# A change to a kernel

A Trainium2 kernel in raw Bass for eight cores. Each change is traced through the code before it is run; then its result is given, and at the end why.

## The inputs

The reference program's inputs, by name, type and shape, before any split over the cores:

~~~text
x: float32 [32, 64, 256]
ctx_2048: float32 [32, 64, 256]
itok_BxS_0_1023: int32 [32, 64]
g_xattn: float32 [4]
g_ffn: float32 [4]
L0_xattn_ln_w: float32 [256]
L0_xattn_ln_b: float32 [256]
L0_xattn_wq: float32 [2048, 256]
L0_xattn_wq_scale: float32 []
L0_xattn_q_in_scale: float32 [256]
L0_xattn_wqx: float32 [2048, 256]
L0_xattn_wqx_scale: float32 []
L0_xattn_qx_in_scale: float32 [256]
L0_xattn_wk: float32 [1024, 256]
L0_xattn_wk_scale: float32 []
L0_xattn_k_in_scale: float32 [256]
L0_xattn_wv: float32 [1024, 256]
L0_xattn_wv_scale: float32 []
L0_xattn_v_in_scale: float32 [256]
L0_xattn_w_kv_x: float32 [2048, 256]
L0_xattn_qln_w: float32 [128]
L0_xattn_qln_b: float32 [128]
L0_xattn_kln_w: float32 [128]
L0_xattn_kln_b: float32 [128]
L0_xattn_qxln_w: float32 [128]
L0_xattn_qxln_b: float32 [128]
L0_xattn_kxln_w: float32 [128]
L0_xattn_kxln_b: float32 [128]
L0_xattn_wproj: float32 [256, 4096]
L0_xattn_proj_w_scale: float32 []
L0_xattn_proj_in_scale: float32 []
L0_xattn_proj_smooth: float32 [4096]
L0_ffn_gate_w: float32 [32, 256]
L0_ffn_wg: float32 [32, 256, 176]
L0_ffn_wu: float32 [32, 256, 176]
L0_ffn_wd: float32 [32, 176, 256]
L0_ffn_swg: float32 [256, 352]
L0_ffn_swu: float32 [256, 352]
L0_ffn_swd: float32 [352, 256]
L1_xattn_q_w: float32 [256, 256]
L1_xattn_q_b: float32 [256]
L1_xattn_k_w: float32 [256, 256]
L1_xattn_k_b: float32 [256]
L1_xattn_v_w: float32 [256, 256]
L1_xattn_v_b: float32 [256]
L1_xattn_k_img_w: float32 [256, 256]
L1_xattn_k_img_b: float32 [256]
L1_xattn_v_img_w: float32 [256, 256]
L1_xattn_v_img_b: float32 [256]
L1_xattn_o_w: float32 [256, 256]
L1_xattn_o_b: float32 [256]
L1_xattn_norm_q_w: float32 [256]
L1_xattn_norm_k_w: float32 [256]
L1_xattn_norm_k_img_w: float32 [256]
L1_ffn_W_up: float32 [1024, 256]
L1_ffn_W_gate: float32 [1024, 256]
L1_ffn_W_down: float32 [256, 1024]
L2_xattn_Wq: float32 [256, 256]
L2_xattn_bq: float32 [256]
L2_xattn_Wkv: float32 [256, 512]
L2_xattn_bkv: float32 [512]
L2_xattn_Wp: float32 [256, 256]
L2_xattn_bp: float32 [256]
L2_ffn_gate_w: float32 [1024, 256]
L2_ffn_gate_b: float32 [1024]
L2_ffn_val_w: float32 [1024, 256]
L2_ffn_val_b: float32 [1024]
L2_ffn_out_w: float32 [256, 1024]
L2_ffn_out_b: float32 [256]
L3_xattn_W_kvc: float32 [256, 64]
L3_xattn_W_dq: float32 [256, 96]
L3_xattn_W_uq: float32 [96, 2048]
L3_xattn_W_qr: float32 [96, 1024]
L3_xattn_W_uk: float32 [64, 2048]
L3_xattn_W_kr: float32 [64, 64]
L3_xattn_W_uv: float32 [64, 2048]
L3_xattn_W_o: float32 [2048, 256]
L3_ffn_w_gate: float32 [1024, 256]
L3_ffn_w_up: float32 [1024, 256]
L3_ffn_w_down: float32 [256, 1024]
~~~

## The kernel

This version passes the check below. Parts that the changes do not touch are left out, as marked.

~~~python
import numpy as np
from contextlib import ExitStack
import concourse.bass as bass
from concourse import mybir
F32 = mybir.dt.float32
# ... lines 6 to 11 stand in the diff
AX = mybir.AxisListType
P = 128
CORES = 8
B_ALL, S, D = 32, 64, 256
B = B_ALL // CORES
T = B * S
NT = T // P
T_KEYS = B_ALL * S
NT_KEYS = T_KEYS // P
KD = D // P
BPT = P // S
# ... lines 23 to 34 left out
    def sb(self, name, shape, dt=F32):
        return self.ctx.enter_context(self.nc.sbuf_tensor(f"{self.name}_{name}", shape, dt))
    def ps(self, name, shape, dt=F32):
        return self.ctx.enter_context(self.nc.psum_tensor(f"{self.name}_{name}", shape, dt))
    def sem(self, name):
        s = self.sem_ctx.enter_context(self.nc.semaphore(f"{self.name}_{name}"))
        self.sems.append(s)
        return s
# ... lines 43 to 52 left out
class Steps:
    def __init__(self, eng, sem, first=0):
        self.eng, self.sem, self.first, self.count = eng, sem, first, 0
    def __call__(self, ins):
        self.count += 1
        ins.then_inc(self.sem, 1)
        self.eng.wait_ge(self.sem, self.first + self.count)
def tile_cols(n, size=P):
    return slice(n * size, (n + 1) * size)
SMALL = (("ln_w", KD), ("ln_b", KD), ("s_in", 4 * KD), ("w_s", 4), ("smooth", 32), ("proj", 2), ("head_ln", 8), ("gates", 8), ("l1x_gain", 2 * KD))
def small_columns(name):
    names = [n for n, _ in SMALL]
    first = sum(width for _, width in SMALL[:names.index(name)])
    return slice(first, first + SMALL[names.index(name)][1])
# ... lines 67 to 74 left out
ROPE = 64
def rope_table():
    half = ROPE // 2
# ... lines 78 to 115 left out
def in_turn(steps, order, units):
    furthest, nearest = (f(ahead for _, ahead, *_ in order) for f in (max, min))
    for m in range(-furthest, units - nearest):
        for name, ahead, *part in order:
            if 0 <= m + ahead < units:
                steps[name](m + ahead, *part)
L0_TENSOR_ORDER = (("turn_normal", 1), ("project", 2, 1), ("turn_probs", 0), ("score", 1), ("mix", 0), ("out", -1), ("project", 3, 0))
L0_SCALAR_ORDER = (("turned", 1), ("copy_probs", 0), ("normals", 2, 0), ("exp", 1), ("normals", 2, 1), ("scale_out", 0))
L0_VECTOR_ORDER = (("count", 2, 0), ("quantise", -1), ("shifts", 2, 0), ("count", 2, 1), ("soft", 1), ("shifts", 2, 1), ("norm_probs", 1))
def l0_xattn(nc, a, env):
    HD = P
    NG, BLOCKS = a["l0_w"].shape[0], a["l0_w"].shape[3]
    HP = (BLOCKS - 4) // 2
    SCALE = float(1.0 / np.sqrt(HD))
    X, HT, CT, ident = env.X, env.HT, env.CT, env.ident
    NORMS = HP + 1
    UNITS = NG * NT
# ... lines 133 to 135 left out
    with ExitStack() as hold:
        sb = lambda name, shape, dt=F32: hold.enter_context(nc.sbuf_tensor(f"l0x_{name}", shape, dt))
# ... lines 138 to 148 left out
        with Stage(nc, "l0x") as st:
            first, second = RowNorm(st, "first"), RowNorm(st, "second")
# ... lines 151 to 164 left out
            top, total, tinv = (st.sb(s, [P, 2 * BPT]) for s in ("top", "total", "tinv"))
# ... lines 166 to 172 left out
            ps_o = ps[:, 5:5 + BPT, 2 * P:2 * P + 2 * HP * S].rearrange("p b (c s) -> p b c s", s=S)
            ps_y = ps[:, 7, :].rearrange("p (n d) -> p n d", d=D)
            ps_h = ps[:, 7, :].rearrange("p (k n t) -> p k n t", k=KD, n=NT)
            names = ("ab_made", "counted", "aggregated", "prob_step", "var_made", "rstd_made", "shift_made", "normal_made", "n_turned", "qk_copied",
                     "scores_made", "soft_step", "exp_made", "probs_made", "p_turned", "p_copied", "o_made", "o_scaled", "y_step", "cat_made", "y_made", "added")
# ... lines 178 to 181 left out
            with st.block() as block:
                @block.sync
                def _(sp):
# ... lines 185 to 191 left out
                    sp.dma_start(CT[:, :, T:T_KEYS], ctxT[:, :, T:T_KEYS]).then_inc(rest_loaded, 16)
# ... lines 193 to 197 left out
                def _(pool):
# ... lines 199 to 207 left out
                    first.power(nc, env, pool)
                    second.power(nc, env, pool)
                    for m in range(UNITS):
# ... lines 211 to 214 left out
                def _(pe):
# ... lines 216 to 254 left out
                    def mix(m):
                        pe.wait_ge(g("p_copied"), m + 1)
                        for att in range(2):
                            for b in range(BPT):
                                rows = slice(b * S, (b + 1) * S)
                                ins = mm(ps_o[:, b, att * HP:(att + 1) * HP, :], value[rows, m % VALUES, att, :], pT[rows, att, :], start=True, stop=True)
                        ins.then_inc(g("o_made"), 1)
                    def out(m):
                        grp, n = divmod(m, NT)
                        pe.wait_ge(g("cat_made"), m + 1)
                        for c in range(2 * HP):
                            ins = mm(ps_y[:, n, :], cat[:, m % DEPTH, c, :], p_buf[:, grp % RING, c, :], start=(m == 0 and c == 0),
                                     stop=(m == UNITS - 1 and c == 2 * HP - 1))
# ... lines 268 to 274 left out
                    in_turn({"project": project, "turn_normal": turn_normal, "score": score, "turn_probs": turn_probs, "mix": mix, "out": out}, L0_TENSOR_ORDER, UNITS)
                @block.scalar
                def _(act):
                    def normals(m, att):
                        act.wait_ge(g("shift_made"), 2 * m + att + 1)
                        if att == 0 and m >= DEPTH:
                            act.wait_ge(g("n_turned"), m - DEPTH + 1)
                        for c in range(NORMS):
                            j = att * NORMS + c
                            ins = nc.scalar.activation(normal[:, m % DEPTH, j, :], ps_ab[:, att, c, :], ACT.Identity, scale=rstd[:, j:j + 1], bias=shift[:, j:j + 1])
                        if att == 0 and m >= VALUES:
                            act.wait_ge(g("o_made"), m - VALUES + 1)
                        ins = nc.scalar.copy(value[:, m % VALUES, att, :], ps_ab[:, att, HP + 1, :])
                        ins.then_inc(g("normal_made"), 1)
                    def turned(m):
                        act.wait_ge(g("n_turned"), m + 1)
                        act.wait_ge(g("scores_made"), m)
                        for att in range(2):
                            w = ln[:, 2 * att, :]
                            nc.scalar.activation(qT[:, att], ps_n[:, 3 * att:3 * att + HP, :].rearrange("p h (b s) -> p b h s", b=BPT), ACT.Identity,
                                                 scale=w[:, 0:1], bias=w[:, 1:2])
                            w = ln[:, 2 * att + 1, :]
                            ins = nc.scalar.activation(kT[:, att, :], ps_n[:, 3 * att + HP, :], ACT.Identity, scale=w[:, 0:1], bias=w[:, 1:2])
                        ins.then_inc(g("qk_copied"), 1)
                    def exp(m):
                        act.wait_ge(g("soft_step"), 2 * m + 2)
                        nc.scalar.activation(scores[:], scores[:], ACT.Exp, scale=SCALE).then_inc(g("exp_made"), 1)
# ... lines 302 to 304 left out
                    def scale_out(m):
                        act.wait_ge(g("o_made"), m + 1)
                        act.wait_ge(g("cat_made"), m)
                        for c in range(2 * HP):
                            ins = nc.scalar.activation(y[:, c, :].rearrange("p (b s) -> p b s", s=S), ps_o[:, :, c, :], ACT.Copy,
                                                       scale=inv_smooth[:, c // HP, m // NT, c % HP:c % HP + 1])
# ... lines 311 to 321 left out
                    for k in range(KD):
                        nc.scalar.activation(HT[:, k, :], ps_h[:, k].rearrange("p n t -> p (n t)"), ACT.Identity,
                                             scale=ln_w[:, k:k + 1], bias=ln_b[:, k:k + 1]).then_inc(HT_made, 1)
                    act.wait_ge(HT_made, KD)
                    act.wait_ge(scales_made, 1)
                    def scale_in(j):
                        for k in range(KD):
                            nc.scalar.activation(x_in[:, j, k, :], HT[:, k, :], ACT.Copy, scale=inv[:, j, k:k + 1]).then_inc(x_scaled, 1)
                    scale_in(0)
                    for j in range(len(LIN)):
# ... lines 332 to 334 left out
                        for k in range(KD):
                            nc.scalar.activation(xs[:, j, k, :], x_in[:, j, k, :], ACT.Copy, scale=s_out[:, j, k:k + 1]).then_inc(xs_made, 1)
                    in_turn({"normals": normals, "turned": turned, "exp": exp, "copy_probs": copy_probs, "scale_out": scale_out}, L0_SCALAR_ORDER, UNITS)
                @block.vector
                def _(dve):
# ... lines 340 to 350 left out
                    def shifts(m, att):
# ... lines 352 to 354 left out
                        nc.vector.scalar_tensor_tensor(out=shift[:, of(att)], in0=mv[:, of(att), 0], scalar=-1.0, in1=rstd[:, of(att)],
                                                       op0=ALU.mult, op1=ALU.mult).then_inc(g("shift_made"), 1)
# ... lines 357 to 362 left out
                    def norm_probs(m):
                        dve.wait_ge(g("exp_made"), m + 1)
                        link = Steps(dve, g("prob_step"), 2 * m)
                        flat = lambda v: v.rearrange("p a b t -> p (a b) t")
                        link(nc.vector.tensor_reduce(total[:], flat(scores[:]), AX.X, ALU.add))
                        link(nc.vector.reciprocal(tinv[:], total[:]))
# ... lines 369 to 379 left out
                    first.count(nc, dve, X)
                    for n in range(NT):
                        first.apply(nc, dve, h[:, n, :], X, n).then_inc(h_made, 1)
# ... lines 383 to 398 left out
                    in_turn({"count": count, "shifts": shifts, "soft": soft, "norm_probs": norm_probs, "quantise": quantise}, L0_VECTOR_ORDER, UNITS)
                    dve.wait_ge(g("y_made"), UNITS)
# ... lines 401 to 411 left out
def mx_limits(nc, link, low, hi, lo, largest):
    link(nc.vector.tensor_scalar(low, low, 0.25, 2.0 ** -126, ALU.mult, ALU.max))
    nc.vector.tensor_scalar(hi, low, largest, None, ALU.mult)
    nc.vector.tensor_scalar(lo, low, -largest, None, ALU.mult)
def mx_round(nc, link, x, work, shared, limits, out, fraction, largest):
# ... lines 417 to 422 left out
    mx_limits(nc, link, low, hi, lo, largest)
    link(nc.vector.tensor_tensor(split(work), split(work), wide(low), ALU.max))
    link(nc.vector.scalar_tensor_tensor(out=x, in0=work, scalar=c, in1=x, op0=ALU.mult, op1=ALU.add))
    link(nc.vector.scalar_tensor_tensor(out=out, in0=work, scalar=-c, in1=x, op0=ALU.mult, op1=ALU.add))
# ... lines 427 to 432 left out
LEAST = 1e-8
V_CHUNK = 512
V_CHUNKS = KD * T_KEYS // V_CHUNK
MX_WIDE = 1024
SUM_PIECES = 8
# ... lines 438 to 444 left out
TURNS = sorted([(first + 7 + half, "v", 2 * o + half) for o, first in enumerate(ROUND_VALUES_AT) for half in range(2)]
# ... lines 446 to 448 left out
class Ahead:
    def __init__(self, nc, a, env, sb):
        self.nc, self.a, self.env = nc, a, env
        self.w_v, self.w_k, self.k_bias, self.v_bias = sb("w_v", [P, KD, D]), sb("w_k", [P, KD, D]), sb("k_bias", [P, D]), sb("v_bias", [P, KD])
        self.stage = sb("stage", [P, 4, T_KEYS])
        self.rounded, self.mx = sb("rounded", [P, T_KEYS], BF16), sb("mx", [P, MX_WIDE], BF16)
# ... lines 455 to 458 left out
        self.junk = sb("junk", [P, SUM_PIECES, T_KEYS // SUM_PIECES], BF16)
        self.shifts = sb("shifts", [P, 2])
        self.sums, self.inv = sb("w_sums", [P, SUM_PIECES, 6]), sb("w_inv", [P, 6])
        names = ("v_loaded", "k_loaded", "cleared", "l1f_loaded", "l2f_loaded0", "l2f_loaded1", "l2f_loaded2", "mx_loaded0", "mx_loaded1", "mx_loaded2", "summed", "totalled", "gamma_step",
                 "scaled", "ternary0", "ternary1", "ternary2", "ternary3", "ternary4", "ternary5", "whole", "v_made", "v_copied", "v_step", "v_shifted", "v_clipped", "v_rounded",
                 "k_made", "k_read", "k_step", "parts_made", "mx_step", "mx_made", "turned", "copied")
        self.sem = {name: env.sem(f"ahead_{name}") for name in names}
# ... lines 466 to 472 left out
    def load(self, sp):
        a, g, env = self.a, self.sem, self.env
        H = a["l1f_downT"].shape[0]
        for j, w in enumerate(("up", "gate")):
            sp.dma_start(env.l1f_up[:, :, j * H:(j + 1) * H], a[f"l1f_{w}T"].rearrange("(k p) h -> p k h", p=P)).then_inc(g["l1f_loaded"], 16)
# ... lines 478 to 489 left out
    def sync(self, sp, b):
# ... lines 491 to 494 left out
        for j, at in enumerate(L2F_LOADS_AT):
            if b == at:
                if j < 2:
                    sp.wait_ge(g["v_rounded"], 2 * (j + 1))
                else:
                    sp.wait_ge(g["whole"], 8)
# ... lines 501 to 534 left out
    TOTALS = ((0, 3), (3, 5), (5, 6))
    def total(self, pe, i):
        first, last = self.TOTALS[i]
        pe.wait_ge(self.sem["summed"], 2 * last)
# ... lines 539 to 543 left out
    def turn(self, pe, kind, i):
# ... lines 545 to 557 left out
        ins.then_inc(g["turned"], 1)
# ... lines 559 to 567 left out
        for o, first in enumerate(ROUND_VALUES_AT):
# ... lines 569 to 579 left out
    def shift_values(self, act, o, half):
# ... lines 581 to 584 left out
        self.nc.scalar.activation(v, v, ACT.Identity, scale=self.v_inv[:, o:o + 1], bias=self.shifts[:, 0:1]).then_inc(self.sem["v_shifted"], 1)
    def whole_values(self, act, o, half):
        act.wait_ge(self.sem["v_clipped"], o + 1)
        if o > 0:
            act.wait_ge(self.sem["turned"], TURN["v", 1] + 1)
# ... lines 590 to 592 left out
        env, j = self.env, i
# ... lines 594 to 600 left out
    def round_ternary(self, act, j, step, half):
# ... lines 602 to 605 left out
        if step == 0:
            act.wait_ge(g["scaled"], 1 + (j >= 3) + (j == 5))
            self.nc.scalar.activation(w, w, ACT.Copy, scale=self.inv[:, j:j + 1]).then_inc(g[f"ternary{j}"], 1)
# ... lines 609 to 612 left out
        else:
            act.wait_ge(g[f"ternary{j}"], half + 3)
            self.nc.scalar.activation(out, w, ACT.Sign, bias=self.shifts[:, 1:2]).then_inc(g["whole"], 1)
    def magnitude(self, act, j, step):
# ... lines 617 to 619 left out
        each, width = SUM_PIECES // w.shape[1], w.shape[1] * w.shape[2] // SUM_PIECES
        act.wait_ge(g["summed"], 2 * j + step)
# ... lines 622 to 624 left out
        ins.then_inc(g["summed"], 1)
    def copy(self, act, kind, i):
        env = self.env
        act.wait_ge(self.sem["turned"], TURN[kind, i] + 1)
# ... lines 629 to 641 left out
        for o, first in enumerate(ROUND_VALUES_AT):
# ... lines 643 to 652 left out
    def scale(self, dve, i):
        g, env = self.sem, self.env
        first, last = self.TOTALS[i]
# ... lines 656 to 659 left out
        add, floor = (1e-8, 0.0) if i == 0 else (0.0, 1e-5)
        link = Steps(dve, g["gamma_step"], 2 * i)
        link(self.nc.vector.tensor_scalar(gamma, self.ps[:, 1, 0:last - first], 1.0 / count, add, ALU.mult, ALU.add))
        link(self.nc.vector.tensor_scalar(gamma, gamma, floor, None, ALU.max))
        self.nc.vector.reciprocal(self.inv[:, first:last], gamma).then_inc(g["scaled"], 1)
    def round_values(self, dve, o, part):
        g, ts = self.sem, self.nc.vector.tensor_scalar
        s, i = self.env.v_scale[:, o:o + 1], self.v_inv[:, o:o + 1]
        link = Steps(dve, g["v_step"], 5 * o + min(part, 2))
        if part < 2:
            dve.wait_ge(g["v_copied"], (o + 1) * T_KEYS // V_CHUNK)
# ... lines 671 to 680 left out
    def round_keys(self, dve, u, part):
        g, nc = self.sem, self.nc
        tt, ts = nc.vector.tensor_tensor, nc.vector.tensor_scalar
        link = Steps(dve, g["k_step"], sum(self.K_LINKS) * u + sum(self.K_LINKS[:part]))
# ... lines 685 to 701 left out
        elif part == 2:
# ... lines 703 to 705 left out
            else:
                dve.wait_ge(g["turned"], TURN["k", NT * u - 1] + 1)
# ... lines 708 to 714 left out
    def round_mx(self, dve, i, part):
# ... lines 716 to 720 left out
        link = Steps(dve, g["mx_step"], sum(self.MX_LINKS) * i + sum(self.MX_LINKS[:part]))
# ... lines 722 to 735 left out
        else:
            if i > 0:
                dve.wait_ge(g["turned"], TURN["mx", i - 1] + 1)
            nc.vector.tensor_tensor(split(self.mx[:]), split(x), least, ALU.max).then_inc(g["mx_made"], 1)
def l0_ffn(nc, a, env):
    E = a["l0f_gateT"].shape[1]
    TOTAL = a["l0f_down"].shape[0]
    ROUTED = TOTAL - a["L0_ffn_swd"].shape[0]
    TOP = 6
    GROUP = 2
# ... lines 746 to 750 left out
    PARTS, SLOT = 3, E
    rows = [min(P, TOTAL - b * P) for b in range(NB)]
    X, HT, ident, identb = env.X, env.HT, env.ident, env.identb
    with ExitStack() as hold:
        sb = lambda name, shape, dt=F32: hold.enter_context(nc.sbuf_tensor(f"l0f_{name}", shape, dt))
# ... lines 756 to 759 left out
        def load_weights(sp, i):
            first, last = i * GROUP * P, min((i + 1) * GROUP * P, TOTAL)
            sp.dma_start(up[:, i % RING, :, 0:last - first], a["l0f_up"][:, :, first:last]).then_inc(loaded[i % RING], 16)
            full = (last - first) // P
            if full:
                sp.dma_start(down[:, i % RING, 0:full, :], a["l0f_down"][first:first + full * P, :].rearrange("(r p) d -> p r d", p=P)).then_inc(loaded[i % RING], 16)
            if first + full * P < last:
                sp.dma_start(down[0:last - first - full * P, i % RING, full, :], a["l0f_down"][first + full * P:last, :]).then_inc(loaded[i % RING], 16)
# ... lines 768 to 770 left out
        with Stage(nc, "l0f_route") as st:
# ... lines 772 to 777 left out
            top, total, inv, more = (st.sb(s, [P, NT]) for s in ("top", "total", "inv", "more"))
# ... lines 779 to 781 left out
            gate_loaded, h_made, x_turned, x_copied, l_made, step, exp_made, found, one_made, parts_made, turned, copied = (st.sem(s) for s in names)
            wide = lambda v: v.unsqueeze(2).to_broadcast([P, NT, E])
            with st.block() as block:
# ... lines 785 to 796 left out
                def _(pe):
# ... lines 798 to 817 left out
                    ins.then_inc(turned, 1)
                @block.scalar
                def _(act):
# ... lines 821 to 827 left out
                    nc.scalar.activation(p[:], p[:], ACT.Exp).then_inc(exp_made, 1)
                    for i in LOTS[2]:
                        ahead.copy_values(act, ps_values, i)
                    act.wait_ge(turned, 1)
# ... lines 832 to 834 left out
                def _(dve):
# ... lines 836 to 842 left out
                    dve.wait_ge(exp_made, 1)
# ... lines 844 to 868 left out
            half, hid = (st.sb(s, [P, DEPTH, T]) for s in ("half", "hid"))
# ... lines 870 to 938 left out
def l1_xattn(nc, a, env):
    NH = 16
    HD = D // NH
# ... lines 942 to 944 left out
    X, ident, CT = env.X, env.ident, env.CT
    c_twice = env.c_twice = env.ctx.enter_context(nc.sbuf_tensor("c_twice", [P, KD, NT * BPT, 2, S], F32))
    with Stage(nc, "l1x") as st:
# ... lines 948 to 960 left out
        top, total, inv = (st.sb(s, [P, NT, NH]) for s in ("top", "total", "inv"))
        probsT, o, oT, y = st.sb("probsT", [P, NT, NH // 2, P]), st.sb("o", [P, NT, D]), st.sb("oT", [P, NT, KD, P]), st.sb("y", [P, NT, D])
        ps_first, ps_t, ps_o = st.ps("ps_first", [P, 2, 512]), st.ps("ps_t", [P, 2 * KD, P]), st.ps("ps_o", [P, NT, D])
# ... lines 964 to 968 left out
        names = ("k_loaded", "q_loaded", "v_loaded", "o_loaded", "bias_loaded", "zeroed", "masked", "xh_made", "x_turned", "x_copied", "c_copied",
                 "qk_made", "v_made", "step", "power_made", "root_made", "qk_normed", "qk_turned", "qk_copied", "keys_made", "value_step", "values_made",
                 "scores_made", "soft_step", "norm_step", "exp_made", "probs_made", "p_turned", "p_copied", "o_made", "o_copied", "o_turned", "oT_copied",
# ... lines 972 to 975 left out
        Q, K, V, O = range(4)
        with st.block() as block:
            @block.sync
            def _(sp):
                for j, w, loaded in ((K, "k_img", "k_loaded"), (Q, "q", "q_loaded"), (V, "v_img", "v_loaded")):
                    sp.dma_start(wT[:, j], a[f"l1x_{w}T"].rearrange("(k p) o -> p k o", p=P)).then_inc(g(loaded), 16)
                for j, w in ((Q, "q"), (K, "k_img"), (V, "v_img"), (O, "o")):
# ... lines 983 to 985 left out
            def _(pool):
# ... lines 987 to 992 left out
                nc.gpsimd.affine_select(out=head_mask[:], in_=head_mask[:], compare_op=ALU.is_ge, fill=0.0, base=0,
                                        pattern=[[-HD, HH]], channel_multiplier=1).then_inc(g("masked"), 1)
                pool.wait_ge(g("masked"), 3)
                nc.gpsimd.affine_select(out=head_mask[:], in_=head_mask[:], compare_op=ALU.is_ge, fill=0.0, base=HD - 1,
                                        pattern=[[HD, HH]], channel_multiplier=-1).then_inc(g("masked"), 1)
# ... lines 998 to 1004 left out
            def _(pe):
# ... lines 1006 to 1010 left out
                def project_values(n):
                    for b in range(BPT):
                        for k in range(KD):
                            ins = mm(ps_v[n][:, b, :], c_twice[:, k, n * BPT + b].rearrange("p h s -> p (h s)"), wT[:, V, k, :], start=(k == 0), stop=(k == KD - 1))
# ... lines 1015 to 1038 left out
                def mix(n):
# ... lines 1040 to 1043 left out
                    for j in range(NH // 2):
                        for b in range(BPT):
                            ins = mm(ps_o[b * S:(b + 1) * S, n, j * 2 * HD:(j + 1) * 2 * HD], probsT[:, n, j, b * S:(b + 1) * S],
                                     values[:, n, b, j * 2 * HD:(j + 1) * 2 * HD], start=True, stop=True)
                    ins.then_inc(g("o_made"), 1)
# ... lines 1049 to 1092 left out
            def _(act):
                def copy_qk(n):
                    act.wait_ge(g("qk_turned"), n + 1)
                    for j in range(2):
                        for k in range(KD):
                            ins = nc.scalar.activation(qkT[:, n, j, k, :], ps_t[:, j * KD + k, :], ACT.Copy, scale=gain[:, j, k:k + 1])
                    ins.then_inc(g("qk_copied"), 1)
                def exp(n):
                    act.wait_ge(g("soft_step"), 2 * n + 2)
                    nc.scalar.activation(scores[:, n], scores[:, n], ACT.Exp, scale=float(SCALE)).then_inc(g("exp_made"), 1)
# ... lines 1103 to 1105 left out
                def copy_mix(n):
                    act.wait_ge(g("o_made"), n + 1)
                    nc.scalar.copy(o[:, n, :], ps_o[:, n, :]).then_inc(g("o_copied"), 1)
# ... lines 1109 to 1126 left out
            def _(dve):
# ... lines 1128 to 1136 left out
                def spread_values(n):
# ... lines 1138 to 1140 left out
                    for b in range(BPT):
                        v = values[:, n, b, :].rearrange("p (j c) -> p j c", c=2 * HD)
                        ins = tt(v, v, pair_mask[:].rearrange("p h c -> p (h c)").unsqueeze(1).to_broadcast([P, NH // 2, 2 * HD]), ALU.mult)
                    ins.then_inc(g("values_made"), 1)
                def scale(n):
# ... lines 1146 to 1161 left out
                def norm_probs(n):
                    link = Steps(dve, g("norm_step"), 2 * n)
                    dve.wait_ge(g("exp_made"), n + 1)
                    link(nc.vector.tensor_reduce(total[:, n, :], scores[:, n], AX.X, ALU.add))
                    link(nc.vector.reciprocal(inv[:, n, :], total[:, n, :]))
# ... lines 1167 to 1179 left out
                for n in range(NT):
                    scale(n)
# ... lines 1182 to 1204 left out
    X, identb = env.X, env.identb
# ... lines 1206 to 1335 left out
class LowRank:
    LOADS = 7
    def __init__(self, nc, a, env):
        self.nc, self.a = nc, a
        self.ctx = env.ctx.enter_context(ExitStack())
        sb = lambda name, shape, dt=F32: self.ctx.enter_context(nc.sbuf_tensor(f"l3x_{name}", shape, dt))
        self.QC, self.KVC, self.HD, self.NH = a["L3_xattn_W_dq"].shape[1], a["L3_xattn_W_kvc"].shape[1], 128, a["l3x_uq"].shape[1]
# ... lines 1343 to 1346 left out
        raw = lambda name, width: self.ctx.enter_context(nc.sbuf_tensor(f"l3x_{name}", [self.HD, self.NH, width], F32))
# ... lines 1348 to 1379 left out
def l1_ffn(nc, a, env):
    H = a["l1f_downT"].shape[0]
    HK = H // P
    X, ident = env.X, env.ident
    upT, downT, gamma = env.l1f_up, env.l1f_down, env.l1f_gamma
    low = env.low_rank = LowRank(nc, a, env)
    with Stage(nc, "l1f") as st:
# ... lines 1387 to 1395 left out
        with st.block() as block:
# ... lines 1397 to 1403 left out
            def _(pe):
# ... lines 1405 to 1415 left out
                for b in range(HK):
                    for first, ps, read, done in ((0, ps_up, silu_made, up_made), (H, ps_gate, hidden_made, gate_made)):
                        if b >= DEPTH:
                            pe.wait_ge(read, b - DEPTH + 1)
                        for k in range(KD):
                            ins = nc.tensor.matmul(ps[:, b % DEPTH, 0:T], upT[:, k, first + b * P:first + (b + 1) * P], xT[:, k, :], start=(k == 0), stop=(k == KD - 1))
# ... lines 1422 to 1426 left out
            def _(act):
                act.wait_ge(x_turned, 1)
                nc.scalar.copy(xT[:].rearrange("p k (n t) -> p n k t", t=P), ps_x[:]).then_inc(x_copied, 1)
                for b in range(HK):
# ... lines 1431 to 1433 left out
                    nc.scalar.activation(act_up[:, b % DEPTH, :], ps_up[:, b % DEPTH, 0:T], ACT.Silu, scale=gamma[:, 0:1]).then_inc(silu_made, 1)
            @block.vector
            def _(dve):
# ... lines 1437 to 1440 left out
                for b in range(HK):
                    dve.wait_ge(silu_made, b + 1)
                    dve.wait_ge(gate_made, b + 1)
                    if b >= DEPTH:
                        dve.wait_ge(down_made, b - DEPTH + 1)
                    nc.vector.scalar_tensor_tensor(out=hidden[:, b % DEPTH, :], in0=ps_gate[:, b % DEPTH, 0:T], scalar=gamma[:, 1:2], in1=act_up[:, b % DEPTH, :],
                                                   op0=ALU.mult, op1=ALU.mult).then_inc(hidden_made, 1)
                dve.wait_ge(scale_made, 1)
                dve.wait_ge(down_made, HK)
# ... lines 1450 to 1457 stand in the diff
    for m in range(units):
        at = m * (T_KEYS // L2_BANK) % L2_BANKS
        long_first = at == L2_BANKS - 2
        widths = (2, 1, 1) if long_first else (1, 2, 1)
        firsts = (0, 2, 3) if long_first else (2, 0, 3)
        for k, (width, first) in enumerate(zip(widths, firsts)):
            banks = [(at + b) % L2_BANKS for b in range(width)]
            assert banks == list(range(banks[0], banks[0] + width))
            all_pieces.append((first * L2_BANK, width * L2_BANK, banks[0], max(last[b] for b in banks)))
            for b in banks:
                last[b] = L2_PIECES * m + k + 1
            at += width
    return all_pieces
def l2_xattn(nc, a, env):
    NH, HD, PARTS = L2_HEADS, L2_HEAD, L2_PARTS
    ROWS = PARTS * HD
    QSCALE = float(1.0 / np.sqrt(HD))
    X, ident, identb = env.X, env.ident, env.identb
    with ExitStack() as hold:
        sb = lambda name, shape, dt=F32: hold.enter_context(nc.sbuf_tensor(f"l2x_{name}", shape, dt))
        PAIR, BASE = 2, L2_BASE
        NB2 = NH // PAIR
        QT, KT, V, v_scale = sb("QT", [P, NB2, T], BF16), env.KT, env.V, env.v_scale
        q_scale, minus_q_scale = sb("q_scale", [P, NT, NH]), sb("minus_q_scale", [P, NT, NH])
        w_p = sb("w_p", [P, KD, D])
        p_bias = sb("p_bias", [P, D])
        with Stage(nc, "l2x_queries") as st:
# ... lines 1485 to 1487 left out
            qk, scale, inv = st.sb("qk", [P, NT, D]), st.sb("scale", [P, NT, NH]), st.sb("inv", [P, NT, NH])
            parts_wide = st.sb("parts", [P, NT, NH, BASE], BF16)
            parts = parts_wide[:, :, :, 0:ROWS].rearrange("p n h (a d) -> p (n h) a d", d=HD)
# ... lines 1491 to 1494 left out
            names = ("cleared", "loaded", "xh_made", "x_turned", "x_copied", "projected", "step", "parts_made", "turned", "copied")
            cleared, loaded, xh_made, x_turned, x_copied, projected, step, parts_made, turned, copied = (st.sem(s) for s in names)
            with st.block() as block:
# ... lines 1498 to 1509 left out
                def _(pe):
# ... lines 1511 to 1524 left out
                    for t in range(NT):
                        for j in range(NB2):
                            ins = nc.tensor.transpose(ps_t[:, t, j, :], parts_wide[:, t, PAIR * j:PAIR * (j + 1), :].rearrange("p h r -> p (h r)"), identb[:])
                        ins.then_inc(turned, 1)
                @block.scalar
                def _(act):
# ... lines 1531 to 1535 left out
                    for t in range(NT):
                        act.wait_ge(turned, t + 1)
                        nc.scalar.copy(QT[:, :, t * P:(t + 1) * P], ps_t[:, t]).then_inc(copied, 1)
                @block.vector
                def _(dve):
                    tt, ts = nc.vector.tensor_tensor, nc.vector.tensor_scalar
                    link = Steps(dve, step)
                    heads = qk[:].rearrange("p n (h d) -> p (n h) d", d=HD)
                    flat = lambda v: v[:].rearrange("p n h -> p (n h)")
                    wide = lambda v: flat(v).unsqueeze(2).to_broadcast([P, NT * NH, HD])
# ... lines 1546 to 1551 left out
                    link(nc.vector.tensor_reduce(flat(scale), heads, AX.X, ALU.max, apply_absolute_value=True))
                    link(ts(scale[:], scale[:], 1.0 / 127.0, LEAST, ALU.mult, ALU.max))
                    link(nc.vector.reciprocal(inv[:], scale[:]))
# ... lines 1555 to 1557 left out
                    link(nc.vector.tensor_copy(q_scale[:], scale[:]))
                    link(ts(minus_q_scale[:], scale[:], -1.0, None, ALU.mult))
                    dve.wait_ge(cleared, 1)
                    for part in range(PARTS):
                        link(nc.vector.tensor_copy(parts[:, :, part, :], heads))
                    dve.sem_inc(parts_made, 1)
        out = sb("out", [P, NT, D])
        with Stage(nc, "l2x") as st:
            WIDE, TURNS_OUT = T_KEYS // 2, L2_LAG + 1
            HT8 = NT_KEYS // 2
# ... lines 1568 to 1580 stand in the diff
            read_by = lambda m, j: L2_PIECES * (m + 1) if j else L2_PIECES * m + (1 if pieces[L2_PIECES * m][1] == WIDE else 2)
            larger_found = st.sem("larger_found")
            with st.block() as block:
                @block.sync
                def _(sp):
                    for m in range(UNITS):
                        p = m % TURNS_OUT
# ... lines 1588 to 1594 stand in the diff
                    nc.gpsimd.memset(ln255[:], LN255).then_inc(constant_made, 1)
                @block.tensor
                def _(pe):
                    def score(m, k):
                        h, n = divmod(m, NT)
                        rows = slice(h % PAIR * BASE, (h % PAIR + 1) * BASE)
                        first, width, bank, free_after = pieces[L2_PIECES * m + k]
                        if free_after > 0:
                            pe.wait_ge(exp_made, free_after)
                        for c in range(0, width, L2_BANK):
                            ins = nc.tensor.matmul(bank_of(bank, width)[:, c:c + L2_BANK], QT[rows, h // PAIR, n * P:(n + 1) * P],
                                                   KT[rows, h // PAIR, first + c:first + c + L2_BANK], start=True, stop=True)
                        ins.then_inc(s_made, 1)
                    def mix(m):
                        h, n = divmod(m, NT)
                        for j in range(2):
                            pe.wait_ge(turned[m % TURNS_OUT][j], 16 * (m // TURNS_OUT + 1))
                        group, of_group = divmod(h, L2_GROUP)
# ... lines 1613 to 1619 stand in the diff
                def _(act):
                    def exp(m, k):
                        h, n = divmod(m, NT)
# ... lines 1623 to 1634 stand in the diff
                        p = slice(m % DEPTH, m % DEPTH + 1)
                        if m >= DEPTH:
                            act.wait_ge(exp_made, L2_PIECES * (m - DEPTH + 1))
                        act.wait_ge(larger_found, m + 1)
                        nc.scalar.activation(shift[:, p], larger[:, p], ACT.Identity, scale=minus_q_scale[:, n, h:h + 1], bias=ln255[:, 0:1]).then_inc(shift_made, 1)
                    act.wait_ge(constant_made, 1)
                    for m in range(UNITS):
                        move(m)
                        for k in range(L2_PIECES):
                            exp(m, k)
                @block.vector
                def _(dve):
                    def find(m, k):
                        _, width, bank, _ = pieces[L2_PIECES * m + k]
                        dve.wait_ge(s_made, L2_PIECES * m + k + 1)
                        if m >= DEPTH and k == 0:
                            dve.wait_ge(larger_found, m - DEPTH + 1)
                        nc.vector.tensor_reduce(top[:, m % DEPTH, k:k + 1], bank_of(bank, width), AX.X, ALU.max).then_inc(topped, 1)
                    def largest(m):
                        p = slice(m % DEPTH, m % DEPTH + 1)
                        dve.wait_ge(topped, L2_PIECES * (m + 1))
# ... lines 1656 to 1666 stand in the diff
                            return
# ... lines 1668 to 1682 stand in the diff
            turned, scaled, y_made, y_read, added = (st.sem(s) for s in ("turned", "scaled", "y_made", "y_read", "added"))
            with st.block() as block:
                @block.tensor
                def _(pe):
                    for k in range(KD):
                        for n in range(NT):
                            ins = nc.tensor.transpose(ps_t[:, k, n * P:(n + 1) * P], out[:, n, k * P:(k + 1) * P], ident[:])
                    ins.then_inc(turned, 1)
                    pe.wait_ge(scaled, KD)
                    for n in range(NT):
# ... lines 1693 to 1696 left out
                def _(act):
                    act.wait_ge(turned, 1)
                    for k in range(KD):
                        nc.scalar.activation(oT[:, k, :], ps_t[:, k, :], ACT.Copy, scale=v_scale[:, k:k + 1]).then_inc(scaled, 1)
# ... lines 1701 to 1706 left out
def l3_xattn(nc, a, env):
    low = env.low_rank
    QC, KVC, HD, NH, LR, HALF, q_up, v_out = low.QC, low.KVC, low.HD, low.NH, low.LR, ROPE // 2, low.q_up, low.v_out
    LOOKBACK = 8
    SCALE = float(1.0 / np.sqrt(HD + ROPE).astype(np.float32))
    BIG = 1e30
    X, ident, CT = env.X, env.ident, env.CT
    with Stage(nc, "l3x") as st:
# ... lines 1715 to 1731 left out
        top, total, inv = (st.sb(s, [P, NT, NH]) for s in ("top", "total", "inv"))
        probsT, oT = st.sb("probsT", [P, NT, NH // 2, P]), st.sb("oT", [P, NT, NH // 2, P])
        ps = st.ps("ps", [P, 8, 512])
        two_banks = lambda bank, width: ps[:, bank:bank + 2, :].rearrange("p b c -> p (b c)").rearrange("p (h c) -> p h c", c=width)
# ... lines 1736 to 1742 left out
        names = ("indexed", "masked", "converted", "xh_made", "x_turned", "x_copied", "low_made", "low_copied",
                 "key_step", "key_made", "key_turned", "keys_copied", "values_made", "values_spread", "q_made", "rope_step",
                 "q_copied", "q_roped", "q_turned", "qT_copied", "mask_step", "masks_made", "scores_made", "s_read", "soft_step", "norm_step", "exp_made",
                 "probs_made", "p_turned", "p_copied", "o_made", "o_copied", "y_made", "added")
# ... lines 1747 to 1751 left out
        with st.block() as block:
# ... lines 1753 to 1763 left out
            def _(pe):
                mm = nc.tensor.matmul
                def project_queries(n, half):
# ... lines 1767 to 1769 left out
                    bank, width = q_bank(n, half), NH // 2 * LR
                    for c in range(2):
                        ins = mm(ps[:, bank + c, :], qcT[:, tile_cols(n)], q_up[:].rearrange("c h r -> c (h r)")[:, half * width + c * 512:half * width + (c + 1) * 512],
# ... lines 1773 to 1800 left out
                def mix(n):
                    pe.wait_ge(g("p_copied"), n + 1)
                    for bank in range(2):
                        pairs_of = slice(bank * NH // 4, (bank + 1) * NH // 4)
# ... lines 1805 to 1807 left out
                        ins.then_inc(g("o_made"), 1)
# ... lines 1809 to 1858 left out
            def _(act):
# ... lines 1860 to 1865 left out
                def exp(n):
                    act.wait_ge(g("soft_step"), 3 * n + 3)
                    nc.scalar.activation(scores[n], scores[n], ACT.Exp).then_inc(g("exp_made"), 1)
# ... lines 1869 to 1871 left out
                def copy_mix(n):
                    for bank in range(2):
                        act.wait_ge(g("o_made"), 2 * n + bank + 1)
                        pairs_of = slice(bank * NH // 4, (bank + 1) * NH // 4)
# ... lines 1876 to 1898 left out
            def _(dve):
# ... lines 1900 to 1959 left out
                def norm_probs(n):
                    dve.wait_ge(g("exp_made"), n + 1)
                    link = Steps(dve, g("norm_step"), 2 * n)
                    link(nc.vector.tensor_reduce(total[:, n, :], scores[n], AX.X, ALU.add))
                    link(nc.vector.reciprocal(inv[:, n, :], total[:, n, :]))
# ... lines 1965 to 1985 left out
    X, identb = env.X, env.identb
# ... lines 1987 to 2089 left out
class Env:
    def __init__(self, nc, a, ctx):
        sb = lambda name, shape, dt=F32: ctx.enter_context(nc.sbuf_tensor(name, shape, dt))
        self.sem = lambda name: ctx.enter_context(nc.semaphore(name))
        self.stored = self.sem("stored")
        self.X = sb("X", [P, NT, D])
        self.CT = sb("CT", [P, KD, T_KEYS])
# ... lines 2097 to 2103 left out
        self.gates = sb("gates", [P, 8])
        self.ctx = ctx
    def keep(self, nc, a):
        sb = lambda name, shape, dt=F32: self.ctx.enter_context(nc.sbuf_tensor(name, shape, dt))
        for layer, hidden, dt in (("l3f", a["L3_ffn_w_gate"].shape[0], BF16), ("l2f", a["l2f_outT"].shape[0], BF16), ("l1f", a["l1f_downT"].shape[0], F32)):
            up, down, gamma = sb(f"{layer}_up", [P, KD, 2 * hidden], dt), sb(f"{layer}_down", [P, hidden // P, D], dt), sb(f"{layer}_gamma", [P, 3])
            if layer == "l1f":
                self.l1f_up, self.l1f_down, self.l1f_gamma = up, down, gamma
            elif layer == "l2f":
                self.l2f_up, self.l2f_down, self.l2f_gamma = up, down, gamma
# ... lines 2114 to 2120 stand in the diff
STAGES = [l0_xattn, l0_ffn, l1_xattn, l1_ffn, l2_xattn, l2_ffn, l3_xattn, l3_ffn]
def program(nc, a, stages=None):
    with ExitStack() as ctx:
        env = Env(nc, a, ctx)
        env.keep(nc, a)
        Stage.used.clear()
        for stage in (STAGES if stages is None else stages):
            stage(nc, a, env)
        store(nc, a, env)
        Stage.used.pop().sem_ctx.close()
# ... lines 2131 to 2161 left out
def kernel(**inputs):
    import concourse.bacc as bacc
    from concourse.bass_utils import run_bass_kernel_spmd
    x = np.asarray(inputs["x"]).reshape(T_KEYS, D)
    ctxT = np.asarray(inputs["ctx_2048"]).reshape(T_KEYS, D).T
# ... lines 2167 to 2179 left out
~~~

## The check

Each version is built for the chip and then run in the instruction-level simulator with its race detector on. The run must end, and the outputs must be finite and agree with the reference within bounds. A version can fail by a data race, a semaphore race, a deadlock, NaN or inf, wrong values, a read of memory that it has not written, or a refusal by the build. The simulator fills memory that was never written with NaN and refuses most reads of bytes that still belong to an earlier tile. The race detector takes semaphore waits and drains, with what follows from them, as order. Queue order serves between TensorE's matmuls and transposes, except in the row-tile case below; on another engine it does not order a compute instruction's write after an earlier compute instruction's read, whatever the distance. It also counts as data races, when nothing orders them, two engines on one PSUM bank and 32-partition quadrant, reads included; two matmuls from different row tiles of one tiling mode into one bank and quadrant; and two Pool instructions in which different Q7 cores both read or both write the same 16 partitions, the cores being counted from each operand's start partition. A wait on an engine's compute instruction covers its earlier compute instructions. Most reads of SBUF or PSUM bytes last written under another tensor's name are refused, padding included.

## Change 1, to the kernel above

~~~diff
--- before.py
+++ after.py
@@ -6,6 +6,7 @@
 BF16 = mybir.dt.bfloat16
 I32 = mybir.dt.int32
 I16 = mybir.dt.int16
+F16 = mybir.dt.float16
 U16 = mybir.dt.uint16
 ALU = mybir.AluOpType
 ACT = mybir.ActivationFunctionType
@@ -1450,8 +1451,9 @@
                 nc.vector.scalar_tensor_tensor(out=X[:], in0=ps_y[:, :, 0:D], scalar=out_scale[:], in1=X[:], op0=ALU.mult, op1=ALU.add).then_inc(added, 1)
 L2_LAG = 2
 L2_TENSOR_ORDER = (("score", 1, 2), ("score", 2, 0), ("score", 2, 1), ("mix", -L2_LAG))
-L2_VECTOR_ORDER = (("find", 1, 2), ("largest", 1), ("widen", 0, 0), ("widen", 0, 1), ("find", 2, 0), ("find", 2, 1), ("finish", -L2_LAG))
-L2_GROUP, L2_WHOLE_DEPTH = 4, 3
+L2_VECTOR_ORDER = (("find", 1, 2), ("largest", 1), ("find", 2, 0), ("find", 2, 1), ("finish", -L2_LAG))
+L2_GROUP = 4
+F16_STEP = 2.0 ** -24
 L2_BANKS, L2_BANK, L2_PIECES = 7, 512, 3
 def score_pieces(units):
     last, all_pieces = [0] * L2_BANKS, []
@@ -1568,13 +1570,12 @@
             UNITS = NH * NT
             pieces = score_pieces(UNITS)
             LN255 = float(np.log(255.0))
-            whole = env.l1f_up[:].rearrange("p a b -> p (a b)").bitcast(I16).rearrange("p (d t) -> p d t", t=T_KEYS)
-            r, rT = st.sb("r", [P, TURNS_OUT, T_KEYS], BF16), st.sb("rT", [P, TURNS_OUT, NT_KEYS, P], BF16)
+            r, rT = st.sb("r", [P, TURNS_OUT, T_KEYS], I16), st.sb("rT", [P, TURNS_OUT, NT_KEYS, P], I16)
             top, larger, shift = st.sb("top", [P, DEPTH, L2_PIECES]), st.sb("larger", [P, DEPTH]), st.sb("shift", [P, DEPTH])
             sums, total, ln255 = st.sb("sums", [P, DEPTH, NT, L2_GROUP, L2_PIECES]), st.sb("total", [P, NT, L2_GROUP]), st.sb("ln255", [P, 1])
             ps_s, ps_o = st.ps("ps_s", [P, L2_BANKS * L2_BANK]), st.ps("ps_o", [P, NT, L2_GROUP * HD])
-            names = ("constant_made", "s_made", "topped", "shift_made", "exp_made", "widened", "o_made", "summed", "out_made")
-            constant_made, s_made, topped, shift_made, exp_made, widened, o_made, summed, out_made = (st.sem(s) for s in names)
+            names = ("constant_made", "s_made", "topped", "shift_made", "exp_made", "o_made", "summed", "out_made")
+            constant_made, s_made, topped, shift_made, exp_made, o_made, summed, out_made = (st.sem(s) for s in names)
             turned = [[st.sem(f"turned{p}{j}") for j in range(2)] for p in range(TURNS_OUT)]
             half = lambda j: slice(j * WIDE, (j + 1) * WIDE)
             bank_of = lambda bank, width: ps_s[:, bank * L2_BANK:bank * L2_BANK + width]
@@ -1588,7 +1589,7 @@
                         if m >= TURNS_OUT:
                             sp.wait_ge(o_made, m - TURNS_OUT + 1)
                         for j in range(2):
-                            sp.wait_ge(widened, 2 * m + j + 1)
+                            sp.wait_ge(exp_made, read_by(m, j))
                             sp.dma_start_transpose(rT[:, p, j * HT8:(j + 1) * HT8, :], r[:, p, half(j)]).then_inc(turned[p][j], 16)
                 @block.gpsimd
                 def _(pool):
@@ -1613,7 +1614,7 @@
                         if n == 0 and of_group == 0:
                             pe.wait_ge(out_made, group)
                         for t in range(NT_KEYS):
-                            ins = nc.tensor.matmul(ps_o[:, n, of_group * HD:(of_group + 1) * HD], rT[:, m % TURNS_OUT, t, :], V[:, t, h * HD:(h + 1) * HD], start=(t == 0), stop=(t == NT_KEYS - 1))
+                            ins = nc.tensor.matmul(ps_o[:, n, of_group * HD:(of_group + 1) * HD], rT[:, m % TURNS_OUT, t, :].bitcast(F16), V[:, t, h * HD:(h + 1) * HD], start=(t == 0), stop=(t == NT_KEYS - 1))
                         ins.then_inc(o_made, 1)
                     in_turn({"score": score, "mix": mix}, L2_TENSOR_ORDER, UNITS)
                 @block.scalar
@@ -1623,12 +1624,13 @@
                         group, of_group = divmod(h, L2_GROUP)
                         first, width, bank, _ = pieces[L2_PIECES * m + k]
                         if k == 0:
-                            if m >= L2_WHOLE_DEPTH:
-                                act.wait_ge(widened, 2 * (m - L2_WHOLE_DEPTH + 1))
+                            if m >= TURNS_OUT:
+                                for j in range(2):
+                                    act.wait_ge(turned[m % TURNS_OUT][j], 16 * (m // TURNS_OUT))
                             act.wait_ge(shift_made, m + 1)
                             if n == 0 and of_group == 0 and group >= DEPTH:
                                 act.wait_ge(summed, 3 * (group - DEPTH + 1))
-                        nc.scalar.activation(whole[:, m % L2_WHOLE_DEPTH, first:first + width], bank_of(bank, width), ACT.Exp, scale=q_scale[:, n, h:h + 1],
+                        nc.scalar.activation(r[:, m % TURNS_OUT, first:first + width], bank_of(bank, width), ACT.Exp, scale=q_scale[:, n, h:h + 1],
                                              bias=shift[:, m % DEPTH:m % DEPTH + 1], accum_out=sums[:, group % DEPTH, n, of_group, k:k + 1]).then_inc(exp_made, 1)
                     def move(m):
                         h, n = divmod(m, NT)
@@ -1656,11 +1658,6 @@
                         if m >= DEPTH:
                             dve.wait_ge(shift_made, m - DEPTH + 1)
                         nc.vector.tensor_reduce(larger[:, p], top[:, m % DEPTH, :], AX.X, ALU.max).then_inc(larger_found, 1)
-                    def widen(m, j):
-                        dve.wait_ge(exp_made, read_by(m, j))
-                        if m >= TURNS_OUT:
-                            dve.wait_ge(turned[m % TURNS_OUT][j], 16 * (m // TURNS_OUT))
-                        nc.vector.tensor_copy(r[:, m % TURNS_OUT, half(j)], whole[:, m % L2_WHOLE_DEPTH, half(j)]).then_inc(widened, 1)
                     def finish(m):
                         group, of_group = divmod(m, NT * L2_GROUP)
                         if of_group < NT * L2_GROUP - 1:
@@ -1668,15 +1665,16 @@
                         link = Steps(dve, summed, 3 * group)
                         if group > 0:
                             dve.wait_ge(out_made, group)
+                        dve.wait_ge(exp_made, L2_PIECES * (m + 1))
                         link(nc.vector.tensor_reduce(total[:], sums[:, group % DEPTH], AX.X, ALU.add))
                         link(nc.vector.reciprocal(total[:], total[:]))
-                        link(nc.vector.tensor_scalar(total[:], total[:], LEAST, None, ALU.max))
+                        link(nc.vector.tensor_scalar(total[:], total[:], LEAST, 1.0 / F16_STEP, ALU.max, ALU.mult))
                         dve.wait_ge(o_made, m + 1)
                         cols = slice(group * L2_GROUP * HD, (group + 1) * L2_GROUP * HD)
                         by_head = lambda v: v.rearrange("p n (h d) -> p n h d", d=HD)
                         nc.vector.tensor_tensor(by_head(out[:, :, cols]), by_head(ps_o[:]),
                                                 total[:].unsqueeze(3).to_broadcast([P, NT, L2_GROUP, HD]), ALU.mult).then_inc(out_made, 1)
-                    in_turn({"find": find, "largest": largest, "widen": widen, "finish": finish}, L2_VECTOR_ORDER, UNITS)
+                    in_turn({"find": find, "largest": largest, "finish": finish}, L2_VECTOR_ORDER, UNITS)
         with Stage(nc, "l2x_out") as st:
             oT, y = st.sb("oT", [P, KD, T]), st.sb("y", [P, NT, D])
             ps_t, ps_y = st.ps("ps_t", [P, KD, T]), st.ps("ps_y", [P, NT, D])
@@ -2114,7 +2112,7 @@
             else:
                 self.l3f_up, self.l3f_down = up, down
         self.KT = sb("KT", [P, L2_HEADS // 2, T_KEYS], BF16)
-        self.V, self.v_scale = sb("V", [P, NT_KEYS, D], BF16), sb("v_scale", [P, KD])
+        self.V, self.v_scale = sb("V", [P, NT_KEYS, D], F16), sb("v_scale", [P, KD])
         self.routing = self.ctx.enter_context(ExitStack())
         self.expert_of = self.routing.enter_context(nc.sbuf_tensor(
             "expert_of", [self.PARTS * self.E, a["l0f_down"].shape[0] - a["L0_ffn_swd"].shape[0]], BF16))
~~~

### Trace

1. The diff, hunk by hunk.
 - `F16 = mybir.dt.float16` is added.
 - `widen` leaves `L2_VECTOR_ORDER`. `L2_WHOLE_DEPTH` goes and `F16_STEP = 2.0 ** -24` comes.
 - `whole` (int16 view of `env.l1f_up`) goes. `r` and `rT` become I16 with the same shapes, 3 slots each. Semaphore `widened` goes.
 - The sync queue's transpose waits `exp_made` at `read_by(m, j)`.
 - `mix` reads `rT...bitcast(F16)`.
 - `exp` waits on `turned` and writes `r[:, m % TURNS_OUT, ...]`.
 - `widen` is deleted from the vector block.
 - `finish` gains a wait on `exp_made` and a factor `1.0 / F16_STEP`.
 - `env.V` becomes F16.

2. Sizes. T = 4*64 = 256, NT = 2, T_KEYS = 2048, NT_KEYS = 16, WIDE = 1024, TURNS_OUT = 3. I16 and F16 have BF16's 2 bytes, so `r`, `rT` and `V` keep their byte counts. `whole` was only a view. No space grows.

3. Does `read_by` cover the columns of each half? With `at` = 0 for m = 0, widths are (1, 2, 1) and firsts (2, 0, 3). Piece 0 writes columns 1024..1535, piece 1 writes 0..1023, piece 2 writes 1536..2047. `read_by(0, 0)` = 2, so half 0 is written. `read_by(0, 1)` = 3, all pieces. For m = 3, at = 12 % 7 = 5, so `long_first` holds with widths (2, 1, 1). Piece 0 writes columns 0..1023 and `read_by(3, 0)` = 10 is its count; `read_by(3, 1)` = 12. `exp_made` rises only with the `exp` instruction, on one engine with a strict FIFO, so a count names a definite piece. In the second form half 1 is transposed only after piece 2. Each transpose reads fully written bytes.

4. Can `exp` overwrite a slot still being transposed? Unit 3 uses slot 0. It waits `turned[0][0]` and `turned[0][1]` at 16*(3//3) = 16, the full counts of unit 0's two transposes. Unit 5 waits slot 2 at 16; unit 6 waits slot 0 at 32. Both halves are awaited before piece 0, so pieces 1 and 2, which follow these waits on the same queue, are covered too. The Trainium skill's page on DMA says only the full 16 means all data landed. Could a later transpose on the same semaphore fill the count early? Unit 3's transpose needs unit 3's exp, which has already waited for the full 16 of unit 0. One transfer per semaphore is in flight, so there is no semaphore race.

5. The other side of the transpose: `rT` slot m % 3 is overwritten after `sp.wait_ge(o_made, m - TURNS_OUT + 1)`. For m = 3 that is 1, which is `mix(0)` finished. `mix(m)` waits `turned[m % 3][j]` at 16*(m//3 + 1), i.e. 16 for m = 0 and 32 for m = 3. Both lines stand unchanged and still match. In the printed stage transposes come only from sync, one stream.

6. Does the new wait close a cycle? `exp(m)` needs the transpose of m-3, which needs `exp(m-3)` and `mix(m-6)`. On TensorE the order at loop index i is score (i+1, 2), (i+2, 0), (i+2, 1), then `mix(i-2)`.
 For m = 6: `exp(6)` needs transpose 3, which needs `o_made` 1, `mix(0)`, at i = 2. Ahead of it on the queue are scores up to (4, 1).
 Score (4, 1) in turn waits on exps of older banks: unit 4 starts at position 16 and its second to third positions reuse 10 and 11, in unit 2. Score (3, 2) takes position 15 and reuses 8, unit 2's first piece. Unit 2's exps wait on no transpose, since m < 3.
 In general, score (m, 2) reuses bank position 4m+3-7 = 4(m-1), so it needs exp(m-1, 0), which needs transpose m-4, which needs `mix(m-7)`; that mix is earlier on the queue, where `mix(m-4)` already precedes score (m, 2). `mix(m-4)` needs transpose m-4, which needs only exp(m-4) and `mix(m-7)`. Every edge goes to an earlier unit.

7. VectorE after the removal. At index i: find(i+1, 2), largest(i+1), find(i+2, 0), find(i+2, 1), finish(i-2). `finish` waits for exp and mix of unit i-2; `mix(i-2)` follows only scores up to (i+2, 1), as do the finds. `mix` of a new group waits `out_made`, from `finish` one index earlier. No cycle. The last indices run only mix and finish, as -2 is the nearest offset.

8. What did the removed `widen` waits order besides the copy? Its `exp_made` wait put ACT's exps before the later reduction of `sums` on VectorE. The inserted `dve.wait_ge(exp_made, L2_PIECES * (m + 1))` precedes `tensor_reduce(total[:], sums...)`; m is the group's last unit, so all the group's accumulator columns are covered.
 For `total`, the previous group's reader is behind `out_made`. Reuse of `sums` waits `summed` at 3*(group - DEPTH + 1), and `finish` still makes three links.
 `top` is guarded by `larger_found`, `larger` by `shift_made`, `shift` by `exp_made`. None rested on `widened`.

9. Do VectorE and ScalarE meet on a score bank? find(m, k) leads to `topped`, then `largest`, `larger_found`, `move`, `shift_made` and only then exp(m, 0). A later find in that bank follows a score that waited `exp_made` at `free_after`, the maximum over its banks. Wide pieces stay inside adjacent banks by the `assert`. The accesses are ordered.

10. Are the values right? Shift is ln 255 - q_scale*larger, so exp gives 0..255 and the I16 write yields the same integers as the old `whole`. An int16 k in 0..255 has fp16 exponent field 0, so it reads as k*2^-24, never NaN or inf. The product sum is 2^-24 times the old one. `finish` computes max(1/total, 1e-8)*2^24, and the scales cancel exactly as powers of two. The clamp comes before the factor, so it keeps its meaning. Sums are taken by the same `accum_out`. Magnitudes: 255*127*2^-24 per term is well inside fp32.
 Whether TensorE keeps fp16 subnormals the Trainium skill does not say. If it flushed them, the outputs would be zero from this stage: a remaining risk of wrong values.

11. V: rounded values, produced into `rounded` (BF16) and turned into `env.V` by the copy, whose lines are left out. An engine copy converts on write, and integers up to 127 are exact in fp16. `mix` now has F16 on both operands. `l2_xattn` takes `env.V` without a view by dtype. No printed line reads `V` elsewhere.

12. Legality. ScalarE writes I16 to SBUF, as it did to `whole`. The skill's DMA page lists bf16 and fp16 as the 2-byte transpose dtypes; I16 has the width, and the transpose only moves bits, but whether a builder check admits int16 by name is not printed. `.bitcast` on an access pattern was already used by the removed `whole` line, and the view keeps tensor `rT`, so the name rule is met. Step 1 and alignment are untouched; the slices start at even bytes.

13. Weighing. No order is lost and counts match. The riskiest new access is ScalarE's direct write into `r` slot m % 3 against the transpose of unit m-3; `act.wait_ge(turned[m % TURNS_OUT][j], 16 * (m // TURNS_OUT))` closes it. What remains is fp16 subnormals in the matmul and the int16 transpose, neither contradicted by a printed line. The forecast is a pass.

Verdict before the run: it passes the check (chance of passing: 86 in 100).

### Result

The version passed the check. It also gave the right result on a Trainium2 chip.

## Why change 1 passed

A near version failed with a data race:

~~~text
RaceCondition: Single-core race (core 0)
READ(l2x_sums) without proper synchronization with prior op WRITE(l2x_sums) which is Activation instruction #671, but this READ is only synchronized with Activation instructions through #670.
Prior Instruction I-6291 : ACT Activation out=[dt.int16@l2x_r_set:[[6144, 128], [1, 1024]], dt.float32@l2x_sums_set+34:[[48, 128], [1, 1]]] in=[dt.float32@l2x_ps_s_set+1024:[[3584, 128], [1, 1024]], dt.float32@l2x_shift_set:[[2, 128], [1, 1]], dt.float32@l2x_q_scale_set+15:[[32, 128], [1, 1]], 0] func=ActivationFunctionType.Exp  update:S[l2x_exp_made]++1
[cut]
~~~

From that version to this one:

~~~diff
--- before.py
+++ after.py
@@ -1666,4 +1666,5 @@
                         if group > 0:
                             dve.wait_ge(out_made, group)
+                        dve.wait_ge(exp_made, L2_PIECES * (m + 1))
                         link(nc.vector.tensor_reduce(total[:], sums[:, group % DEPTH], AX.X, ALU.add))
                         link(nc.vector.reciprocal(total[:], total[:]))
~~~

The easiest thing to lose was the order between the last `exp` writes to `sums` and `finish`'s reduction. Before the change, `widen(31, 1)` waited `exp_made` at `read_by(31, 1)` = 96, ahead of `finish(31)`, so removing `widen` removed that wait. `dve.wait_ge(exp_made, L2_PIECES * (m + 1))` restores it: 3*32 = 96.

The near version lacks only that line. Its message names the write `l2x_sums_set+34` and `q_scale_set+15`. With strides 48 and 32, DEPTH is 2 and there are 16 heads. Offset 34 is slot 1, n = 0, of_group 3, k = 1. Head 15 makes it unit 30, piece 1, the 92nd exp.

The read is `finish(31)`: only `finish` reads `sums`, and unit 30 belongs to the group that `finish(31)` reduces. VectorE's last find, (31, 2), follows a score at position 127, which reuses position 120 and so waited only for exp (30, 0), the 91st. That matches "only synchronized with Activation instructions through #670". The `o_made` wait comes after the reduction. Earlier groups have later finds: at index 9, find (11, 1) reaches exps of unit 9 before `finish(7)`. So only the last group was exposed.

The rule is the check's: semaphore waits and drains, with what follows from them, count as order. Slot reuse of `r` stays safe through `act.wait_ge(turned[m % TURNS_OUT][j], 16 * (m // TURNS_OUT))`; no run shows the version without it (not run).

The trace in hindsight. The forecast was right. Step 8 decided it: it tied `widen`'s removed `exp_made` wait to `sums` and the added wait in `finish`. It did not show that only the last group depends on it.

Step 6 is false where it says "Every edge goes to an earlier unit": `mix(0)` stands on the queue behind score (4, 1), and `exp(m)` needs its own unit's score. The dependencies are still acyclic.

Step 13 ranked the write to `r` as riskiest; the near run shows a fault at `sums`.

The passes settle, for this kernel, the doubts on fp16 subnormals (step 10) and the int16 transpose (step 12). Step 11 rested on the left-out copy into `env.V`.

To carry over. When a pass between two engines is removed, list every later read that its waits also ordered, and test the last group separately, because later units' waits no longer cover it there.
